# A change to a kernel

A Trainium2 kernel in Tile. Each change is traced through the code before it is run; then its result is given, and at the end why.

## The inputs

From the reference program:

~~~python
kernel_name = 'mk_gnn_preln_d1_gnn_r8_98e71b'
_drawn_inputs = setup_inputs
def setup_inputs(seed: int=0):
    np.random.seed(seed)
    _w = jnp.asarray
    def _rec_inputs():
        import jax
        import jax.numpy as jnp
        _gk = jax.random.key(seed)
        x = -0.0005121 + 1.001 * jax.random.normal(jax.random.fold_in(_gk, 1), (12500, 64), jnp.float32)
        _s = jax.random.randint(jax.random.fold_in(_gk, 2), (100000,), 0, 12500, jnp.int32)
        _d = jax.random.randint(jax.random.fold_in(_gk, 3), (100000,), 0, 12500, jnp.int32)
        _loop = jnp.arange(12500, dtype=jnp.int32)
        src = jnp.concatenate([_s, _d, _loop])
        dst = jnp.concatenate([_d, _s, _loop])
        _o = jnp.argsort(dst, stable=True)
        src = src[_o]
        dst = dst[_o]
        edge_weight1 = jax.random.uniform(jax.random.fold_in(_gk, 12), (212500, 1), jnp.float32, 0.0, 0.999999)
        return (x, src, dst, edge_weight1)
    x, src, dst, edge_weight1 = _rec_inputs()
    def _L0_gnn_setup():
        import jax, jax.numpy as jnp
        import numpy as np
        N_NODES = 6250
        N_EDGES = 100000
        NODE_NF = 64
        HIDDEN_NF = 128
        def _linear_params(key, fan_in, fan_out):
            kw, kb = jax.random.split(key)
            bound = 1.0 / np.sqrt(fan_in)
            W = jax.random.uniform(kw, (fan_in, fan_out), minval=-bound, maxval=bound, dtype=jnp.float32)
            b = jax.random.uniform(kb, (fan_out,), minval=-bound, maxval=bound, dtype=jnp.float32)
            return (W, b)
        key = jax.random.key(seed)
        ks = jax.random.split(key, 8)
        h = jax.random.normal(ks[0], (N_NODES, NODE_NF), dtype=jnp.float32)
        row = jax.random.randint(ks[1], (N_EDGES,), 0, N_NODES)
        col = jax.random.randint(ks[2], (N_EDGES,), 0, N_NODES)
        dist = jax.random.uniform(ks[3], (N_EDGES, 1), dtype=jnp.float32)
        eW1, eb1 = _linear_params(ks[4], 2 * NODE_NF + 1, HIDDEN_NF)
        eW2, eb2 = _linear_params(ks[5], HIDDEN_NF, HIDDEN_NF)
        nW1, nb1 = _linear_params(ks[6], HIDDEN_NF + NODE_NF, HIDDEN_NF)
        nW2, nb2 = _linear_params(ks[7], HIDDEN_NF, NODE_NF)
        return {'h': h, 'row': row, 'col': col, 'dist': dist, 'eW1': eW1, 'eb1': eb1, 'eW2': eW2, 'eb2': eb2, 'nW1': nW1, 'nb1': nb1, 'nW2': nW2, 'nb2': nb2}
    _L0_gnn_all = _L0_gnn_setup()
    _L0_gnn_in = {k: v for k, v in _L0_gnn_all.items() if k in ('eW1', 'eb1', 'eW2', 'eb2', 'nW1', 'nb1', 'nW2', 'nb2')}
    del _L0_gnn_all
    return {'x': x, 'src': src, 'dst': dst, 'edge_weight1': edge_weight1, 'L0_gnn_eW1': _L0_gnn_in['eW1'], 'L0_gnn_eb1': _L0_gnn_in['eb1'], 'L0_gnn_eW2': _L0_gnn_in['eW2'], 'L0_gnn_eb2': _L0_gnn_in['eb2'], 'L0_gnn_nW1': _L0_gnn_in['nW1'], 'L0_gnn_nb1': _L0_gnn_in['nb1'], 'L0_gnn_nW2': _L0_gnn_in['nW2'], 'L0_gnn_nb2': _L0_gnn_in['nb2']}
def setup_inputs(seed=0):
    import zlib
    import numpy as np
    out = dict(_drawn_inputs(seed))
    spreads = {}
    factors = {'edge_weight1': 43.543, 'L0_gnn_eb1': 2.706, 'L0_gnn_nb1': 4.602}
    for name, (base, spread) in spreads.items():
        noise = np.random.default_rng([zlib.crc32(name.encode()), seed]).standard_normal(out[name].shape)
        drawn = base * np.exp(spread * noise) if base else spread * noise
        out[name] = jnp.asarray(drawn.astype(out[name].dtype))
    for name, factor in factors.items():
        out[name] = (out[name] * factor).astype(out[name].dtype)
    return out
~~~

## The kernel

This version passes the check below. Parts that the changes do not touch are left out, as marked.

~~~python
import itertools
from contextlib import ExitStack
import concourse.bass as bass
import concourse.tile as tile
from concourse import mybir
from concourse._compat import with_exitstack
from concourse.masks import make_identity
F32 = mybir.dt.float32
F32R = mybir.dt.float32r
F16 = mybir.dt.float16
BF16 = mybir.dt.bfloat16
I32 = mybir.dt.int32
AF = mybir.ActivationFunctionType
OP = mybir.AluOpType
# ... lines 15 to 17 left out
P = 128
L = 125
WL = 60
STEP = 25
SPAN = 3 * STEP + WL
FEW = 12
HB = 64
BLK = 1024
HALF = BLK // 2
TB = BLK // P
PAIR = 2 * BLK
G = 4
W = 144
EPS = 1e-5
LEVELS = [(1, 18, 0), (1, 32, 0), (2, 57, 32), (2, 79, 96), (2, 100, 96), (2, 121, 128), (1, 133, 64), (1, 144, 64)]
LEVELS += [(1, 158, 32), (1, 168, 64), (1, 178, 96), (1, 188, 96), (1, 199, 64), (1, 208, 96)]
ENDS = [P * sum(n for n, _, _ in LEVELS[: w + 1]) for w in range(len(LEVELS))]
SURE = [end - spare for end, (_, _, spare) in zip(ENDS, LEVELS)]
ROWS = ENDS[-1]
CAP = ROWS // P
FIRST = 4
ZP, ZB = 96, 5
# ... lines 40 to 45 left out
def halves(ap):
    return ap.bitcast(F32R)
@with_exitstack
def tile_gnn(ctx: ExitStack, tc: tile.TileContext, x, src, dst, ew, eW1, eb1, eW2, eb2, nW1, nb1, nW2, nb2, out):
    nc = tc.nc
    N, D = x.shape
    H = eW2.shape[0]
    E = src.shape[0]
    assert D == 64 and H == P and N % L == 0
    NB = N // L
# ... lines 56 to 66 left out
    const = ctx.enter_context(tc.tile_pool(name="const", bufs=1))
# ... lines 68 to 74 left out
        for w, (_, _, spare) in enumerate(LEVELS)
        for r in range(SURE[w], ENDS[w], P)
        for B in range(0, NB // G, ZB)
# ... lines 78 to 80 left out
    def fill(w, B, r):
        part = quads[B : B + ZB, r * G * W : min(r + P, ENDS[w]) * G * W].rearrange("b (r n) -> r b n", r=ZP)
# ... lines 83 to 88 left out
        for part in (slice(0, 112), slice(112, L)):
            dma(to[part], of[part])
    CH = 12
    NE, EARLY, FIRST_PAIRS = 16, 30, 3
    x_rows = x.rearrange("(l b) d -> l b d", b=NB)
    feeding, listing = ExitStack(), ExitStack()
    fp = feeding.enter_context(tc.tile_pool(name="fp", bufs=3, side="right"))
    fp1 = feeding.enter_context(tc.tile_pool(name="fp1", bufs=1, side="right"))
    lp = listing.enter_context(tc.tile_pool(name="lists", bufs=1, side="right"))
    xss = [fp1.tile([P, CH, D], F32, name=f"xs{i}") for i in range(3)]
    x0 = lp.tile([P, NE, D], F32, name="x0")
    srcR = lp.tile([NP, PAIR], I32, name="srcR")
    NT = -(-NP // HB)
    dstR = lp.tile([P, NT, 2, HALF], I32, name="dstR")
    sf, t = (lp.tile([NP, PAIR], F32, name=n) for n in ("sf", "t"))
    f = lp.tile([P, NT, 2, HALF], F32, name="f")
    lo = lp.tile([P, NT, 2], F32, name="lo")
    ewR, ewH = (lp.tile([NP, PAIR], F32, name=n) for n in ("ewR", "ewH"))
    ident = const.tile([P, P], F32, name="ident")
    make_identity(nc, ident)
    part_i = const.tile([P, 1], I32, name="part_i")
    nc.gpsimd.iota(part_i, pattern=[[0, 1]], base=0, channel_multiplier=1)
    nodes_i = const.tile([P, L], I32, name="nodes_i")
    nc.gpsimd.iota(nodes_i, pattern=[[1, L]], base=1, channel_multiplier=0)
    diff = const.tile([P, P], I32, name="diff")
    nc.gpsimd.iota(diff, pattern=[[1, P]], base=0, channel_multiplier=-1)
    w1 = const.tile([P, 2, H], F32, name="w1")
    w1n = const.tile([P, H], F32, name="w1n")
# ... lines 117 to 119 left out
    NW = 3
    wins = [const.tile([P, 2, 2, 2, H], F32, name=f"win{i}") for i in range(NW)]
    sels = [const.tile([P, P], BF16, name=f"sel{i}") for i in range(NW)]
    nc.gpsimd.memset(wins[0], 0.0)
    nc.gpsimd.memset(srcR[96:NP, LAST:], N)
    nc.gpsimd.memset(ewR[96:NP, LAST:], 0.0)
    for a in range(2):
        for g in range(2):
            nc.gpsimd.memset(dstR[a * HB + HB // 2 : (a + 1) * HB, NT - 1, g], (a + 2 * g) * STEP)
    for win in wins[1:]:
        nc.gpsimd.memset(win, 0.0)
    vec = lambda v, lo_, n, m: bass.AP(tensor=v.tensor, offset=v.offset + lo_, ap=[[PAIR, n], [1, m]])
    MORE = LAST - BLK - HALF
    def load_x0(j0, j1):
        nc.sync.dma_start(x0[:, j0:j1], x[j0 * P : j1 * P, :].rearrange("(p j) d -> p j d", j=j1 - j0))
    def load_sources(h):
        at = h * BLK
        for p0, p1, n in ((0, 96, BLK), (96, NP - 1, BLK), (NP - 1, NP, min(BLK, LAST - at))):
            nc.sync.dma_start(srcR[p0:p1, at : at + n], vec(src, p0 * PAIR + at, p1 - p0, n))
    def load_weights():
        for p0, p1, n in ((0, 96, PAIR), (96, NP - 1, PAIR), (NP - 1, NP, LAST)):
            nc.sync.dma_start(ewR[p0:p1, :n], vec(ew, p0 * PAIR, p1 - p0, n))
    def load_destinations(T):
        n, end = min(HB, NP - T * HB), T == NT - 1
        for a in range(2):
            for g in range(2):
                at = g * BLK + a * HALF
                whole = n - (end and a == 1 and g == 1)
                nc.sync.dma_start(dstR[a * HB : a * HB + whole, T, g], vec(dst, T * HB * PAIR + at, whole, HALF))
        if end:
            at = HB + n - 1
            nc.sync.dma_start(dstR[at : at + 1, T, 1, :MORE], vec(dst, (NP - 1) * PAIR + BLK + HALF, 1, MORE))
            last = bass.AP(tensor=dst.tensor, offset=dst.offset + E - FEW, ap=[[PAD, 1], [0, PAD // FEW], [1, FEW]])
            nc.sync.dma_start(dstR[at : at + 1, T, 1, MORE:].rearrange("p (r e) -> p r e", e=FEW), last)
    three = lp.tile([3, H], F32, name="three")
    three2 = lp.tile([3, 2, H], F32, name="three2")
    ew0 = lp.tile([2 * 2, HALF], F32, name="ew0")
    ew0s = [lp.tile([2 * 2, HALF], F32, name=f"ew0{i}") for i in range(2)]
    nc.scalar.dma_start(three[0:2, :], rows_of(eW1[2 * D : 2 * D + 1, :], 2))
    nc.scalar.dma_start(three[2:3, :], rows_of(eb1, 1))
    nc.scalar.dma_start(ew0, bass.AP(tensor=ew.tensor, offset=ew.offset, ap=[[HALF, 4], [1, HALF]]))
    load_x0(0, G)
    load_destinations(0)
    load_sources(0)
    ones = const.tile([1, P], F32, name="ones")
    nc.vector.memset(ones, 1.0)
# ... lines 166 to 209 stand in the diff
    rowsD = const.tile([P, NT, 2, HALF], BF16, name="rowsD")
    tb0 = dram.tile([P * NE, 2 * H], F32, name="tb0")
    tb00 = dram.tile([P * G, 2 * H], F32, name="tb00")
    ta_buckets, tb_buckets = (t.rearrange("(l b) f -> l b f", b=NB) for t in (ta, tb))
    def product(s, hr, ps, tag, to):
        abs_ = []
        for a in range(2):
            half = slice(a * D, (a + 1) * D)
            ab = ps.tile([P, G // 2, H], F32, name="ab", tag=tag)
            for i in range(G // 2):
                nc.tensor.matmul(
                    ab[:, i], hr[half, i, :], w1[half, s, :], start=i == 0, stop=False, skip_group_check=True
                )
            abs_.append(ab)
        to = to.rearrange("l (i a) k h -> l a k i h", a=2)
        for a in range(2):
            nc.scalar.copy(halves(to[:, a, 0]), abs_[a])
        for a in range(2):
            nc.tensor.matmul(
                abs_[a], halves(less), halves(to[:, a, 0]), start=False, stop=True, skip_group_check=True
            )
        for a in range(2):
            nc.scalar.copy(halves(to[:, a, 1]), abs_[a])
    own = dram.tile([P, NB // G, G * L], F32, name="own")
# ... lines 234 to 244 stand in the diff
    w1g = const.tile([P, H], F32, name="w1g")
    w2n = const.tile([P, D], F32, name="w2n")
    nb1c = const.tile([P, 1], F32, name="nb1c")
    nb2b = const.tile([P, D], F32, name="nb2b")
    b2f = const.tile([P, G, H], F32, name="b2f")
    eb2r = b2f[0:1, 0, :]
    def later_weights():
        nc.sync.dma_start(b2f[0:1], bass.AP(tensor=eb2.tensor, offset=eb2.offset, ap=[[0, 1], [0, G], [1, H]]))
        nc.sync.dma_start(w2, eW2)
        nc.sync.dma_start(w1g, nW1[D:, :])
        nc.sync.dma_start(w2n, nW2)
        nc.sync.dma_start(nb1c, bass.AP(tensor=nb1.tensor, offset=nb1.offset, ap=[[1, P], [1, 1]]))
        nc.sync.dma_start(nb2b, rows_of(nb2, P))
        for a in range(2):
            nc.sync.dma_start(w1n[a * D : (a + 1) * D, :], nW1[:D, :])
    out_rows = out.rearrange("(l b) d -> l b d", b=NB)
    def nodes_in(B, sb):
        b = B * G
        xr = sb.tile([L, G, D], F32, name="xr")
        rows16(nc.sync.dma_start, xr, x_rows[:, b : b + G, :])
        nc.gpsimd.tensor_tensor(xr, xr, nb2b[:L, None, :].to_broadcast([L, G, D]), op=OP.add)
        zo = sb.tile([P, G * L], F32, name="zo")
        nc.sync.dma_start(zo, own[:, B, :])
        return xr, zo
    def nodes(B, xr, zo, ps, sb, tag, bank=None, then=()):
        b = B * G
        sums = aggT[:, b : b + G, :].rearrange("p t l -> p (t l)")
        zs = sb.tile([P, G, L], F32, name="zs")
# ... lines 273 to 276 left out
        else:
            z = ps.tile([P, G * L], F32, name="z", tag=tag)
            nc.tensor.matmul(z, w1g, sums, start=True, stop=True)
            nc.vector.tensor_tensor(zo, z, zo, op=OP.add)
            nc.scalar.activation(zsv, zo, AF.Silu, bias=nb1c)
        yield
        o = ps.tile([L, G, D], F32, name="o", tag=tag)
        for t in range(G):
            nc.tensor.matmul(o[:, t, :], zs[:, t, :], w2n, start=True, stop=True)
        yield
        os_ = sb.tile([L, G, D], F32, name="os")
        nc.vector.tensor_tensor(os_, o, xr, op=OP.add)
        for more in then:
            nc.vector.tensor_copy(bank, more())
        yield
        rows16(nc.sync.dma_start, out_rows[:, b : b + G, :], os_)
    NQ, NA, NO = 4, 3, 5
    ld = ctx.enter_context(tc.tile_pool(name="ld", bufs=3))
    wk = ctx.enter_context(tc.tile_pool(name="wk", bufs=2))
    cnt = ctx.enter_context(tc.tile_pool(name="cnt", bufs=1))
    qsp = ctx.enter_context(tc.tile_pool(name="qs", bufs=8))
    top = ctx.enter_context(tc.tile_pool(name="to", bufs=6))
    with work:
        mm = work.enter_context(tc.tile_pool(name="mm", bufs=4, space=PSUM))
        p2p = work.enter_context(tc.tile_pool(name="p2", bufs=2, space=PSUM))
        sgp = work.enter_context(tc.tile_pool(name="sg", bufs=1, space=PSUM))
        misc = sgp.tile([P, G * P], F32, name="misc")
# ... lines 304 to 316 stand in the diff
        def load_rows(s):
            if s < nblocks:
                p, g = s // 2, s % 2
                if g == 0:
                    for a in range(2):
                        at = a * HB + WL
                        nc.sync.dma_start(extras[p % 2][at : at + 2], ews[:, p, :, a])
        def spread(s):
            if s < nblocks:
                p, g = s // 2, s % 2
                bc = mm.tile([P, HALF], F32, name="bc", tag="mm")
                nc.tensor.matmul(bc, sels[p % NW], rowsD[:, p // HB, g], start=True, stop=True)
                lists[s] = bc
        def load(s, rows=True):
            if s < nblocks:
                p, g = s // 2, s % 2
                win = wins[p % NW]
                table, end = (tb0, NE * P) if s < EARLY else (tb, NB * P)
# ... lines 335 to 337 left out
                if g == 0:
                    of = identb[:, p % HB :: HB][:, :, None].to_broadcast([P, 2, HB])
                    nc.scalar.copy(sels[p % NW].rearrange("p (a m) -> p a m", a=2), of)
                    at = nc.sync.value_load(base_i[:, p : p + 1], min_val=0, max_val=end - SPAN)
                    for a in range(2):
                        rows = table[bass.ds(at, SPAN), :]
                        of = [[2 * H, WL], [4 * STEP * H, 2], [1, 2 * H]]
                        of = bass.AP(tensor=rows.tensor, offset=rows.offset + 2 * a * STEP * H, ap=of)
                        nc.sync.dma_start(win[a * HB : a * HB + WL, :, a].rearrange("p g k h -> p g (k h)"), of)
                blk[s] = [win[:, g], ld.tile([P, HALF], F32, name="pick")]
            if rows:
                load_rows(s + 1)
        def count(s):
            if s >= nblocks:
                return
            for _ in before_count.pop(s, ()):
                pass
            win, pick = blk[s]
            p, g = s // 2, s % 2
            def picked():
                bc = lists.pop(s)
                nc.vector.scalar_tensor_tensor(halves(pick), bc, same, extras[p % 2][:, g], op0=OP.is_equal, op1=OP.add)
            n = min(BLK, E - s * BLK)
            mine = bkt[:, g * TB : (g + 1) * TB, p]
            oh = cnt.tile([P, TB, NB], BF16, name="oh")
# ... lines 363 to 366 left out
            for k, m, at in shape:
                if k * m:
                    nc.vector.tensor_tensor(
                        oh[:k, at : at + m],
                        numbers[:k, None, :].to_broadcast([k, m, NB]),
                        mine[:k, at : at + m, None].to_broadcast([k, m, NB]),
# ... lines 373 to 375 left out
            with nc.allow_low_precision("whole numbers up to eight"):
                nc.vector.tensor_reduce(each, oh.rearrange("p t b -> p b t"), AX.X, OP.add)
            spread(s)
            yield
            if s:
                counted(s - 1)
            nc.tensor.matmul(upto, before, each, start=False, stop=True, skip_group_check=True)
            summed[s] = each
            picked()
            terms = cnt.tile([P, TB, NB + TB], F32, name="terms")
            alike = cnt.tile([P, TB, TB], BF16, name="alike")
            wide = [P, TB, TB]
            nc.vector.tensor_tensor(
                alike, mine[:, :, None].to_broadcast(wide), mine[:, None, :].to_broadcast(wide), op=OP.is_equal
# ... lines 390 to 395 left out
            to = top.tile([P, TB], I32, name="to")
# ... lines 397 to 399 left out
        def counted(s):
            nc.tensor.matmul(upto, since, summed.pop(s), start=False, stop=True, skip_group_check=True)
            limits = [(SURE[w] + 0.1, OP.is_gt) for w in ready_at if s + 1 == ready_at[w]]
# ... lines 403 to 423 left out
        def send(s):
            p, g = s // 2, s % 2
            win, pick = blk.pop(s)
# ... lines 427 to 431 left out
            for i in range(2):
# ... lines 433 to 444 left out
                same = [(slice(0, 2), 2)] if mine == [(2 * i, 2), (2 * i + 1, 2)] else [
                    (slice(t % 2, t % 2 + 1), k) for t, k in mine
                ]
                for ts, k in same:
                    nc.scalar.copy(qs[:, ts, :k, :H], qp[:, ts, :k, :])
                for ts, k in same:
                    at = places[:, i, ts, :k]
                    nc.scalar.copy(qs[:, ts, :k, H:], at[:, :, :, None].to_broadcast(list(at.shape) + [W - H]))
                for a in range(2):
                    for t in range(2 * i, 2 * i + 2):
# ... lines 455 to 464 left out
                        tc.declare_no_dep(ins, group="rows", reason="each edge has a row of its own")
                        tc.declare_no_dep(ins, group="loads", reason="loaded ranks were full before")
                        for w in filled:
                            if s < ready_at[w]:
                                tc.declare_no_dep(ins, group=f"fills{w}", reason="ranks before the empty slots")
# ... lines 470 to 474 left out
                yield
        last_rows = {}
        def send_all(s0, s1):
            for s in range(s0, s1):
                load(s + 2, s != 1)
                i, rest = divmod(s - FILL0, FILL_EACH)
                if rest == 0 and 0 <= i < len(fills):
                    fill(*fills[i])
                if s == 0:
                    for _ in send(s):
                        pass
                for j, _ in enumerate(itertools.zip_longest(send(s) if s else (), count(s + 1))):
# ... lines 487 to 489 left out
                    pending[needed[s]] -= j == PIECES - 1
                    yield
                if s + 1 == nblocks:
                    pending[needed[s]] -= 1
                    yield
        batches = [(w, B, n) for w, (n, _, _) in enumerate(LEVELS) for B in range(NB // G)]
        steps = [(w, B, n, g) for w, B, n in batches for g in range(n)]
        PIECES = 1 + TB // G
        pending = [needed.count(w) for w in range(len(LEVELS))]
        batch, st, fetched = {}, {}, []
        final = (len(LEVELS) - 1) * (NB // G)
        most = max(n for _, _, n in batches)
        def fetch(i):
            if i >= len(batches):
                return
            c, B, n = batches[i]
            assert not any(pending[: c + 1])
            at = B * G * ROWS + G * (ENDS[c] - n * P)
            qt = ld2.tile([P, G * most, W], F32, name="qt")
            ins = nc.sync.dma_start(
                qt[:, : G * n, :].rearrange("p j w -> p (j w)"),
                q[at : at + G * n * P, :].rearrange("(p j) w -> p (j w)", p=P),
            ).ins
            for later in range(c + 1, len(LEVELS)):
                tc.declare_no_dep(ins, group=f"rows{later}", reason="these ranks were full before")
# ... lines 515 to 522 stand in the diff
            c, B, n = batches[i]
            while B not in done_a:
                next(feed)
            a = lda.tile([P, G, 2 * H], F32, name="a")
            nc.sync.dma_start(a, ta_buckets[:, B * G : B * G + G])
            batch[c, B][1] = a
        def of(k):
            c, B, n, g = steps[k]
            return batch[c, B], [((g * G + t) % n * G + (g * G + t) // n, (g * G + t) // n) for t in range(G)]
        def s_turn(k):
            tops = st[k]["one"].rearrange("p g l -> p (g l)").bitcast(BF16)
            lr = mm.tile([L, G, P], F32, name="lr", tag="mm")
            for t in range(G):
                nc.tensor.matmul(lr[:, t, :], tops[:, 2 * t * L + 1 : 2 * (t + 1) * L : 2], identb, start=True, stop=True)
            st[k]["lr"] = lr
        def s_one_t(k):
            oneT = wk.tile([L, G, P], F32, name="oneT")
            nc.scalar.copy(halves(oneT), st[k].pop("lr"))
            st[k]["oneT"] = oneT
        def s_pt(k):
            (qt, a, _), tiles = of(k)
            oneT = st[k].pop("oneT")
            pt = mm.tile([P, G, P], F32, name="pt", tag="mm")
            for t, (j, _) in enumerate(tiles):
                nc.tensor.matmul(
                    pt[:, t, :], qt[:, j, :H], ident, is_transpose=True, start=t == 0, stop=False, skip_group_check=True
                )
            for b, same in itertools.groupby(range(G), lambda t: tiles[t][1]):
                same = list(same)
                cols = slice(same[0], same[-1] + 1)
                for i in range(2):
                    nc.tensor.matmul(
                        pt[:, cols, :],
                        halves(a[:L, b, i * H : (i + 1) * H]),
                        halves(oneT[:, cols, :]),
                        start=False,
                        stop=i == 1,
                        skip_group_check=True,
                    )
            e1 = wk.tile([P, G, P], F32, name="e1")
# ... lines 563 to 568 stand in the diff
                    fetched.append(0)
                    fetch(len(fetched) - 1)
                fetch_a(c * (NB // G) + B + NA)
        def s_one(k):
            (qt, _, _), tiles = of(k)
            c, B, n, g = steps[k]
            wide = [P, G // n, n, L]
            loc = qt[:, : G * n, H : H + 1].rearrange("p (j b) w -> p b j w", b=G)
            one = ones_.tile([P, G, L], F32, name="one")
            nc.vector.tensor_tensor(
                one.rearrange("p (b j) l -> p b j l", j=n),
                (spots if c < len(LEVELS) - 1 else nodes1)[:, None, None, :].to_broadcast(wide),
                loc[:, tiles[0][1] : tiles[0][1] + G // n].to_broadcast(wide),
# ... lines 582 to 584 left out
        def s_bias(k):
            p2 = p2p.tile([P, G, H], F32, name="p2")
            nc.scalar.copy(p2, b2f)
            st[k]["p2"] = p2
        def s_p2(k):
            e1, p2 = st[k].pop("e1"), st[k].pop("p2")
# ... lines 591 to 597 left out
        def s_seg(k):
            c, B, n, g = steps[k]
            item, tiles = of(k)
            if g == 0:
                item[2] = sgp.tile([P, G, L], F32, name="seg")
            e2, one = st[k].pop("e2"), st[k].pop("one")
            for t, (j, b) in enumerate(tiles):
                nc.tensor.matmul(item[2][:, b, :], e2[:, t, :], one[:, t, :], start=j < G, stop=j >= G * (n - 1))
        def s_add(k):
            c, B, n, g = steps[k]
            if g < n - 1:
                return
            v = aggT[:, B * G : B * G + G, :]
            seg = batch.pop((c, B))[2]
            if c == 0:
                nc.vector.tensor_copy(v, seg)
            else:
                nc.vector.tensor_tensor(v, v, seg, op=OP.add)
            if c == len(LEVELS) - 1:
                if B == 0:
                    nc.vector.tensor_copy(bank, node_in[0][1])
                then = [lambda: node_in[B + 1][1]] if B + 1 < NB // G else []
                tails.append(nodes(B, *node_in[B], mm, ndp[1], "mm", bank, then))
        tails, node_in = [], {}
# ... lines 622 to 625 left out
        def norm(xs, n):
            xs = xs[:, :n, :]
            wide = [P, n, D]
            mean = fp.tile([P, NE], F32, name="mean")[:, :n]
            nc.vector.tensor_reduce(mean, xs, AX.X, OP.add)
            nc.vector.tensor_scalar(mean, mean, 1.0 / D, None, op0=OP.mult)
            cen = fp1.tile([P, CH, D], F32, name="cen")[:, :n]
            nc.vector.tensor_tensor(cen, xs, mean[:, :, None].to_broadcast(wide), op=OP.subtract)
            nc.scalar.activation(xs, cen, AF.Square)
            yield
            var = fp.tile([P, NE], F32, name="var")[:, :n]
            nc.vector.tensor_reduce(var, xs, AX.X, OP.add)
            nc.vector.tensor_scalar(var, var, 1.0 / D, EPS, op0=OP.mult, op1=OP.add)
            nc.scalar.activation(var, var, AF.Sqrt)
            yield
# ... lines 641 to 671 left out
        def products(b0, g, xs):
# ... lines 673 to 680 left out
            for a in range(2):
                half = slice(a * D, (a + 1) * D)
                nc.tensor.matmul(zo[a], w1n[half, :], hr[half, :, :L], start=True, stop=True)
            for a in range(2):
                nc.scalar.copy(zos.rearrange("p (i a l) -> p i a l", a=2, l=L)[:, :, a], zo[a])
            yield
# ... lines 687 to 691 left out
            yield
            nc.sync.dma_start(tb_buckets[:, b : b + G, :], got.rearrange("p g k h -> p g (k h)"))
            done_b.append(b // G)
            yield
        def turns(todo, width):
            todo, doing = [x if type(x) is tuple else (None, x) for x in todo], []
            while todo or doing:
                if todo and len(doing) < width and (todo[0][0] is None or todo[0][0] in ready):
                    doing.append(todo.pop(0)[1])
                for d in list(doing):
                    if next(d, 0) == 0:
                        doing.remove(d)
                    else:
                        yield
        lim = lp.tile([P, NT], F32, name="lim")
        more = lp.tile([P, 1], F32, name="more")
        def limits():
            nc.vector.memset(lim, float(NB * P - SPAN))
            nc.vector.tensor_scalar(
                lim[:, 0:1], row[:, 0:1], EARLY / 2 - 0.5, float((NB - NE) * P), op0=OP.is_gt, op1=OP.mult
            )
            nc.vector.tensor_scalar(
                more, row[:, 0:1], FIRST_PAIRS - 0.5, float((NE - G) * P), op0=OP.is_gt, op1=OP.mult
            )
            nc.vector.scalar_tensor_tensor(lim[:, 0:1], lim[:, 0:1], float(G * P - SPAN), more, op0=OP.add, op1=OP.add)
        def destinations(T):
            firstf = fp.tile([P, 1], F32, name="firstf")
            nc.scalar.copy(firstf, dstR[:, T, 0, 0:1])
            first = mm.tile([P, 1], F32, name="first", tag="mm")
            nc.tensor.matmul(first, twice, firstf, start=True, stop=True)
            yield
# ... lines 723 to 725 left out
            nc.tensor.transpose(lot, base, ident)
            nc.vector.tensor_scalar(lo[:, T, 0:1], base, row[:, 1:2], None, op0=OP.add)
            nc.vector.tensor_scalar(lo[:, T, 1:2], lo[:, T, 0:1], float(2 * STEP), None, op0=OP.add)
            yield
            nc.scalar.copy(base_i[:, T * HB : (T + 1) * HB], lot[:, :HB])
            yield
            nc.scalar.copy(f[:, T], dstR[:, T])
            yield
            nc.vector.tensor_tensor(rowsD[:, T], f[:, T], lo[:, T, :, None].to_broadcast([P, 2, HALF]), op=OP.subtract)
            yield
        def sources(h):
            of = slice(h * BLK, (h + 1) * BLK)
            nc.scalar.copy(sf[:, of], srcR[:, of])
            yield
            nc.vector.tensor_scalar(t[:, of], sf[:, of], 0.5 - NB / 2, 1.0 / NB, op0=OP.add, op1=OP.mult)
            nc.vector.tensor_scalar(t[:, of], t[:, of], float(3 * 2**22), None, op0=OP.add)
            nc.vector.tensor_scalar(t[:, of], t[:, of], -float(3 * 2**22), None, op0=OP.add)
            yield
            nc.vector.scalar_tensor_tensor(sf[:, of], t[:, of], -float(NB), sf[:, of], op0=OP.mult, op1=OP.add)
            yield
            for v, to in ((t, locE), (sf, bkt)):
                for k0 in range(h * TB, (h + 1) * TB, 4):
                    tr = mm.tile([P, 4, NP], F32, name="tr", tag="mm")
                    for k in range(4):
                        nc.tensor.transpose(tr[:, k, :], v[:, (k0 + k) * P : (k0 + k + 1) * P], ident[:NP, :NP])
                    nc.scalar.add(to[:, k0 : k0 + 4, :], tr, 1.0 if to is locE else 0.0)
                    yield
        def first_weights():
            nc.scalar.copy(halves(ew0s[0]), ew0)
# ... lines 755 to 766 stand in the diff
        def checks():
            ends = lp.tile([P, 2, 2 * NT], F32, name="ends")
            fv, low = f.rearrange("p t g e -> p (t g) e"), lo.rearrange("p t g -> p (t g)")
            for i, (op, sign, limit) in enumerate(((OP.max, 1.0, WL - 0.5), (OP.min, -1.0, 0.5))):
                for j in range(2 * NT):
                    nc.vector.tensor_reduce(ends[:, i, j : j + 1], fv[:, j : j + 1, :], AX.X, op)
                    yield
                nc.vector.tensor_tensor(ends[:, i, :], ends[:, i, :], low, op=OP.subtract)
                nc.vector.tensor_scalar(ends[:, i, :], ends[:, i, :], sign, limit, op0=OP.mult, op1=OP.is_gt)
                yield
            nc.vector.tensor_reduce(bad[:, 0:1], ends.rearrange("p i g -> p (i g)"), AX.X, OP.max)
            yield
        def groups():
            starts = list(range(0, NB, CH))
            size = lambda b0: min(CH, NB - b0)
            of = [(b0, size(b0), xss[i % len(xss)]) for i, b0 in enumerate(starts)]
            todo = [loaded(*of[0]), loaded(*of[1]), normed(*of[0])]
            for i, b0 in enumerate(starts):
                if i + 2 < len(starts):
                    todo.append((b0, loaded(*of[i + 2])))
                todo += [(b0, products(b0, g, of[i][2])) for g in range(0, size(b0), G)]
                if i + 1 < len(starts):
                    todo.insert(len(todo) - size(b0) // G + 1, normed(*of[i + 1]))
            return todo
        done_a, done_b, ready = [], [], set()
        with listing:
            todo = groups()
            lists_, rows_, src0, src1 = destinations(0), norm(x0[:, :G], G), sources(0), sources(1)
# ... lines 795 to 832 stand in the diff
                nc.tensor.matmul(p2, ones, b2f[0:1], start=True, stop=True)
                nc.scalar.copy(b2f, p2)
        aggp = ctx.enter_context(tc.tile_pool(name="aggp", bufs=1))
        aggT = aggp.tile([P, NB, L], F32, name="aggT")
        ld2 = work.enter_context(tc.tile_pool(name="ld2", bufs=NQ))
        lda = work.enter_context(tc.tile_pool(name="lda", bufs=NA))
        ones_ = work.enter_context(tc.tile_pool(name="ones", bufs=NO))
        ndp = []
        pieces = send_all(2 * FIRST, nblocks)
        LEAD = 3 * PIECES
        total = PIECES * (nblocks - 2 * FIRST)
        goal_of = lambda w: min(PIECES * (LEVELS[w][1] - 2 * FIRST) + LEAD, total)
        for done in range(1, goal_of(0) + 1):
            next(pieces)
            for _ in range(3):
                next(feed, None)
        for i in range(NQ):
# ... lines 850 to 855 left out
        for w in range(1, len(LEVELS)):
            start = w * (NB // G) - (NQ if w < len(LEVELS) - 1 else 3)
            by = sum(x[2] for x in batches[: start + 1]) - 2
            marks.append((hooks * (by - first), goal_of(w)))
        opens = [PIECES * (end - 2 * FIRST) for _, end, _ in LEVELS]
# ... lines 861 to 863 left out
        at = 0
        ending = [(s_add, -2), (s_seg, -1), None, None, (s_add, -1), None, None]
        for k in range(first, len(steps) + 1):
            for s in turn if k < len(steps) else ending:
                if s is None:
                    w, _, n, g = steps[min(max(k, 0), len(steps) - 1)]
                    now = max(now, sent_by[opens[w]] + PLAN_FETCH) + PLAN_STEP[n] / hooks
                    while len(marks) > 1 and at >= marks[1][0]:
                        marks.pop(0)
                    (t0, n0), (t1, n1) = (marks * 2)[:2]
                    goal = n0 + (n1 - n0) * (at + 1 - t0) / max(t1 - t0, 1)
                    if ndp:
                        goal = n1 if at + 1 == t1 else n0
                    while done < total and (done + 1 <= goal + 0.001 or ndp and sent - now < PLAN_AHEAD):
                        next(pieces, None)
                        done += 1
                        now = max(now + PLAN_PIECE, sent - PLAN_ROOM)
                        sent = max(sent, now) + PLAN_SENT
                        sent_by[done] = sent
                    at += 1
# ... lines 884 to 890 stand in the diff
                else:
                    f, ahead = s
                    if 0 <= k + ahead < len(steps):
                        f(k + ahead)
        for t in tails:
            for _ in t:
                pass
    flag = nc.values_load(flag_i[0:1, 0:1], min_val=0, max_val=1000)
    with tc.If(flag > 0):
        general_sums(tc, N, E, NB, H, src, dst, ew, ta, tb, aggT, eW1[2 * D : 2 * D + 1, :], eb1, w2, ident, ones, eb2r, part)
        with tc.tile_pool(name="fin", bufs=2) as fin, tc.tile_pool(name="fps", bufs=4, space=PSUM) as fps:
            for B in range(NB // G):
                for _ in nodes(B, *nodes_in(B, fin), fps, fin, "fps"):
                    pass
def general_sums(tc, N, E, NB, H, src, dst, ew, ta, tb, aggT, w1d_row, eb1, w2, ident, ones, eb2r, part):
# ... lines 906 to 908 left out
    with ExitStack() as ctx:
        gd = ctx.enter_context(tc.tile_pool(name="gd", bufs=1, space=DRAM))
        gc = ctx.enter_context(tc.tile_pool(name="gc", bufs=1))
        gw = ctx.enter_context(tc.tile_pool(name="gw", bufs=1))
        gp = ctx.enter_context(tc.tile_pool(name="gp", bufs=1, space=PSUM))
# ... lines 914 to 920 left out
        nc.sync.dma_start(
            sums.rearrange("(p r) d -> p r d", r=NR), zero[:, None, :].to_broadcast([P, NR, H])
        )
        diff = gc.tile([P, P], I32, name="diff")
        nc.gpsimd.iota(diff, pattern=[[1, P]], base=0, channel_multiplier=-1)
        before = gc.tile([P, P], F32, name="before")
        nc.vector.tensor_scalar(before, diff, 0.0, None, op0=OP.is_lt)
        spare = gc.tile([P, 1], F32, name="spare")
        nc.vector.tensor_scalar(spare, part, float(N), None, op0=OP.add)
        def tile_of(at, n):
            col = lambda v: v[bass.ds(at, n)].rearrange("(p o) -> p o", o=1)
            si = gw.tile([P, 1], I32, name="si")
            nc.sync.dma_start(si[:n], col(src))
            di = gw.tile([P, 1], I32, name="di")
            nc.sync.dma_start(di[:n], col(dst))
            w = gw.tile([P, 1], F32, name="w")
            nc.sync.dma_start(w[:n], ew[bass.ds(at, n), :])
            pre = gw.tile([P, H], F32, name="gpre")
            nc.vector.tensor_scalar(pre[:n], w1d[:n], w[:n], None, op0=OP.mult)
            nc.vector.tensor_tensor(pre[:n], pre[:n], eb1b[:n], op=OP.add)
            for k, (idx, table) in enumerate(((si, ta[:]), (di, tb[:]))):
# ... lines 942 to 948 left out
                nc.vector.tensor_tensor(got[:n, :H], got[:n, :H], got[:n, H:], op=OP.add)
                nc.vector.tensor_tensor(pre[:n], pre[:n], got[:n, :H], op=OP.add)
# ... lines 951 to 953 left out
            nc.tensor.transpose(srow[:n, :n], sf[:n].to_broadcast([n, n]), ident[:n, :n])
            same = gw.tile([P, P], F32, name="same")
            nc.vector.tensor_tensor(same[:n, :n], srow[:n, :n], sf[:n].to_broadcast([n, n]), op=OP.is_equal)
            scr = gw.tile([P, P], F32, name="scr")
            nc.vector.tensor_tensor(scr[:n, :n], same[:n, :n], before[:n, :n], op=OP.mult)
# ... lines 959 to 976 left out
            add = gw.tile([P, H], F32, name="gadd")
# ... lines 978 to 1019 left out
~~~

## The check

Each version is built for the chip and then run in the instruction-level simulator with its race detector on. The run must end, and the outputs must be finite and agree with the reference within bounds. A version can fail by a data race, a semaphore race, a deadlock, NaN or inf, wrong values, a read of memory that it has not written, or a refusal by the build. The simulator fills memory that was never written with NaN and refuses most reads of bytes that still belong to an earlier tile. Tile gives a tile its slot at its first write; tiles of one tag take their slots in the order in which the code first writes them, while other ready work may be reordered; a deadlock over slots is found when the kernel is built.

## Change 1, to the kernel above

~~~diff
--- before.py
+++ after.py
@@ -166,44 +166,45 @@
     warm = const.tile([1, 1], F32, name="warm")
     nc.scalar.activation(warm, ones[:, 0:1], AF.Sqrt)
     none = const.tile([P, NB], BF16, name="none")
+    bad = const.tile([P, 2], F32, name="bad")
+    part, part1, same, plus = (const.tile([P, 1], F32, name=n) for n in ("part", "part1", "same", "plus"))
+    flag_i = const.tile([1, 1], I32, name="flag_i")
+    row = const.tile([P, 2], F32, name="row")
+    extras = [const.tile([P, 2, HALF], F32, name=f"extra{i}") for i in range(2)]
+    twice = lp.tile([P, P], F32, name="twice")
+    nodes1 = const.tile([P, L], F32, name="nodes1")
+    zone = const.tile([P, NB], F32, name="zone")
+    less = const.tile([P, P], F32, name="less")
+    identb, before, since = (const.tile([P, P], BF16, name=n) for n in ("identb", "before", "since"))
+    earlier = const.tile([P, TB, TB], BF16, name="earlier")
+    def extra_row(extra):
+        nc.scalar.copy(extra, plus[:, :, None].to_broadcast([P, 2, HALF]))
     nc.vector.memset(none, 0.0)
-    bad = const.tile([P, 2], F32, name="bad")
-    nc.vector.memset(bad, 0.0)
-    part = const.tile([P, 1], F32, name="part")
     nc.vector.tensor_copy(part, part_i)
-    flag_i = const.tile([1, 1], I32, name="flag_i")
-    same = const.tile([P, 1], F32, name="same")
-    plus = const.tile([P, 1], F32, name="plus")
     nc.vector.tensor_scalar(plus, part, HB - 0.5, None, op0=OP.is_gt)
     nc.vector.scalar_tensor_tensor(same, plus, -float(HB), part, op0=OP.mult, op1=OP.add)
-    row = const.tile([P, 2], F32, name="row")
     nc.vector.tensor_copy(row[:, 0:1], same)
     nc.vector.tensor_scalar(row[:, 1:2], plus, float(STEP), None, op0=OP.mult)
     nc.vector.tensor_scalar(plus, same, float(WL + 2), None, op0=OP.is_equal)
     nc.vector.scalar_tensor_tensor(same, plus, -1e6, same, op0=OP.mult, op1=OP.add)
-    extras = [const.tile([P, 2, HALF], F32, name=f"extra{i}") for i in range(2)]
-    for extra in extras:
-        nc.scalar.copy(extra, plus[:, :, None].to_broadcast([P, 2, HALF]))
-    twice = lp.tile([P, P], F32, name="twice")
-    nc.vector.tensor_copy(
-        twice.rearrange("k (a m) -> k a m", a=2), ident[:, None, :HB].to_broadcast([P, 2, HB])
-    )
-    nodes1 = const.tile([P, L], F32, name="nodes1")
-    nc.vector.tensor_copy(nodes1, nodes_i)
-    identb = const.tile([P, P], BF16, name="identb")
-    nc.vector.tensor_copy(identb, ident)
-    less = const.tile([P, P], F32, name="less")
-    nc.vector.tensor_scalar(halves(less), ident, -1.0, None, op0=OP.mult)
-    part1 = const.tile([P, 1], F32, name="part1")
-    nc.vector.tensor_scalar(part1, part, 1.0, None, op0=OP.add)
-    before = const.tile([P, P], BF16, name="before")
+    extra_row(extras[0])
     nc.vector.tensor_scalar(before, diff, 0.5, float(G), op0=OP.is_gt, op1=OP.mult)
-    since = const.tile([P, P], BF16, name="since")
-    nc.vector.tensor_scalar(since, diff, 0.5, float(G), op0=OP.is_lt, op1=OP.mult)
-    earlier = const.tile([P, TB, TB], BF16, name="earlier")
-    nc.vector.memset(earlier, 0.0)
-    for j in range(1, TB):
-        nc.vector.memset(earlier[:, j, :j], float(G))
+    def tables():
+        nc.vector.tensor_copy(
+            twice.rearrange("k (a m) -> k a m", a=2), ident[:, None, :HB].to_broadcast([P, 2, HB])
+        )
+        nc.vector.tensor_scalar(halves(less), ident, -1.0, None, op0=OP.mult)
+        yield
+        nc.vector.tensor_copy(identb, ident)
+        nc.vector.tensor_copy(nodes1, nodes_i)
+        yield
+        nc.vector.tensor_scalar(since, diff, 0.5, float(G), op0=OP.is_lt, op1=OP.mult)
+        nc.vector.memset(earlier, 0.0)
+        for j in range(1, TB):
+            nc.vector.memset(earlier[:, j, :j], float(G))
+        nc.vector.memset(bad, 0.0)
+        nc.vector.tensor_scalar(part1, part, 1.0, None, op0=OP.add)
+        yield
     ta = dram.tile([P * NB, 2 * H], F32, name="ta")
     tb = dram.tile([P * NB, 2 * H], F32, name="tb")
     ews = dram.tile([2, NP, 2, 2, HALF], F32, name="ews")
@@ -234,11 +235,10 @@
     bkt = const.tile([P, 2 * TB, NP], BF16, name="bkt")
     locE = const.tile([P, 2 * TB, NP], BF16, name="locE")
     base_i = const.tile([1, NT * HB], I32, name="base_i")
-    def last_rows_of(win, queue):
+    def last_rows_of(win):
         for a in range(2):
             at = a * HB + WL
-            for g in range(2):
-                queue.dma_start(win[at : at + 3, g, a], three2)
+            nc.gpsimd.dma_start(win[at : at + 3, :, a], three2[:, None].to_broadcast([3, 2, 2, H]))
     for xs in xss:
         nc.gpsimd.memset(xs, 0.0)
     w2 = const.tile([P, H], F32, name="w2")
@@ -304,13 +304,19 @@
         upto, numbers, spots = misc[:, :NB], misc[:, NB : 2 * NB], misc[:, 2 * NB : 2 * NB + L]
         bank = misc[:, : G * L]
         nc.tensor.matmul(misc, before, none[:, 0:1].to_broadcast([P, G * P]), start=True, stop=True)
-        nc.vector.tensor_scalar(numbers, nodes1[:, :NB], -1.0, None, op0=OP.add)
-        nc.vector.tensor_copy(spots, nodes1)
-        zone = const.tile([P, NB], F32, name="zone")
-        nc.vector.tensor_scalar(zone, nodes1[:, :NB], -(0.5 + G / 2), 1.0 / G, op0=OP.add, op1=OP.mult)
-        nc.vector.tensor_scalar(zone, zone, float(3 * 2**22), None, op0=OP.add)
-        nc.vector.tensor_scalar(zone, zone, -float(3 * 2**22), None, op0=OP.add)
-        nc.vector.scalar_tensor_tensor(zone, zone, float(ROWS * G - G), numbers, op0=OP.mult, op1=OP.add)
+        def zones():
+            nc.vector.tensor_scalar(numbers, nodes1[:, :NB], -1.0, None, op0=OP.add)
+            nc.vector.tensor_copy(spots, nodes1)
+            yield
+            yield from zone_steps()
+            nc.vector.tensor_copy(upto, zone)
+            yield
+        def zone_steps():
+            nc.vector.tensor_scalar(zone, nodes1[:, :NB], -(0.5 + G / 2), 1.0 / G, op0=OP.add, op1=OP.mult)
+            nc.vector.tensor_scalar(zone, zone, float(3 * 2**22), None, op0=OP.add)
+            nc.vector.tensor_scalar(zone, zone, -float(3 * 2**22), None, op0=OP.add)
+            nc.vector.scalar_tensor_tensor(zone, zone, float(ROWS * G - G), numbers, op0=OP.mult, op1=OP.add)
+            yield
         blk, lists, ranked, summed = {}, {}, {}, {}
         nblocks = -(-E // BLK)
         needed = [min(w for w, (_, end, _) in enumerate(LEVELS) if s < end) for s in range(nblocks)]
@@ -515,8 +521,6 @@
             tc.add_manual_dep(ins, last_rows[LEVELS[c][1] - 1].name, AFTER)
             tc.add_to_no_dep_group("loads", ins)
             batch[c, B] = [qt, None, None]
-            if c == len(LEVELS) - 1:
-                node_in[B] = nodes_in(B, ndp[0])
         def fetch_a(i):
             if i >= len(batches):
                 return
@@ -563,6 +567,8 @@
             nc.scalar.activation(e1, pt, AF.Silu)
             st[k]["e1"] = e1
             c, B, n, g = steps[k]
+            if c == len(LEVELS) - 1:
+                node_in[B] = nodes_in(B, ndp[0])
             if g == n - 1:
                 i = c * (NB // G) + B
                 while len(fetched) <= i + NQ and (len(fetched) < final or i + 3 >= final):
@@ -755,12 +761,12 @@
             yield
             nc.vector.tensor_tensor(ew0s[1], ew0, ew0s[0], op=OP.subtract)
             for i in range(2):
-                nc.scalar.dma_start(ews[i, 0].rearrange("g a e -> (g a) e"), ew0s[i])
+                nc.sync.dma_start(ews[i, 0].rearrange("g a e -> (g a) e"), ew0s[i])
             yield
         def edge_weights():
             nc.vector.tensor_tensor(ewR, ewR, ewH, op=OP.subtract)
             for i, v in enumerate((ewH, ewR)):
-                nc.scalar.dma_start(ews[i, 1:], v[1:].rearrange("p (g a e) -> p g a e", g=2, a=2))
+                nc.gpsimd.dma_start(ews[i, 1:], v[1:].rearrange("p (g a e) -> p g a e", g=2, a=2))
             load_rows(2)
             load_rows(4)
             yield
@@ -795,38 +801,53 @@
             made = [first_rows(g) for g in range(0, NE, G)]
             before_count = {1: src1, 2: edge_weights()}
             firstw = first_weights()
+            consts, zone_ = tables(), zones()
+            next(rows_)
+            next(consts)
+            next(lists_)
+            limits()
+            next(rows_)
+            next(firstw)
+            next(lists_)
+            next(rows_)
+            next(lists_)
+            next(src0)
+            next(made[0])
+            next(lists_)
             nc.vector.tensor_copy(halves(three2[:, 0, :]), three)
             nc.vector.tensor_tensor(three2[:, 1, :], three, three2[:, 0, :], op=OP.subtract)
-            last_rows_of(wins[0], nc.gpsimd)
-            limits()
-            order = [rows_, lists_, rows_, firstw, lists_, src0, rows_, made[0], src0, firstw, lists_, made[0], src0]
-            order += [lists_, made[0], lists_]
-            for part_ in order:
+            for win in wins:
+                last_rows_of(win)
+            for part_ in (src0, made[0], firstw, src0, consts, made[0]):
                 next(part_)
-            nc.vector.tensor_copy(upto, zone)
             load(0)
             load_rows(0)
             load(1, rows=False)
             load_sources(1)
-            load_weights()
+            for part_ in (lists_, zone_, zone_, zone_):
+                next(part_)
             for _ in src0:
                 pass
-            for _ in count(0):
+            extra_row(extras[1])
+            count0 = count(0)
+            next(count0)
+            next(consts)
+            for _ in count0:
                 pass
-            load_destinations(1)
-            load_x0(G, NE)
-            for _ in range(2):
-                list(todo.pop(0))
-            for win in wins[1:]:
-                last_rows_of(win, nc.sync)
-            later_weights()
-            rest = turns(todo, 3)
+            next(src1)
+            rest = turns(todo[2:], 3)
             feed = itertools.chain(norm(x0[:, G:], NE - G), turns(made[1:], 2), destinations(1))
-            feed = itertools.chain(feed, itertools.islice(rest, 40), checks(), rest)
+            feed = itertools.chain(feed, itertools.islice(rest, 36), checks(), rest)
             for i, _ in enumerate(send_all(0, 2 * FIRST)):
                 if i == 0:
+                    load_weights()
                     nc.scalar.copy(halves(ewH), ewR)
-                for _ in range(0 if i < PIECES else 2 if i < 2 * PIECES else 4):
+                    load_x0(G, NE)
+                    load_destinations(1)
+                    for part_ in todo[:2]:
+                        list(part_)
+                    later_weights()
+                for _ in range(0 if i < PIECES else 1 if i < 2 * PIECES else 2 if i < 3 * PIECES else 4):
                     next(feed, None)
             for _ in range(2):
                 p2 = p2p.tile([P, G, H], F32, name="p2")
@@ -884,7 +905,7 @@
                     for _ in range(2):
                         if not ndp and next(feed, 0) == 0:
                             feeding.close()
-                            for name, bufs in (("nd_in", NQ + 2), ("nd", 2)):
+                            for name, bufs in (("nd_in", NQ + 1), ("nd", 3)):
                                 ndp.append(work.enter_context(tc.tile_pool(name=name, bufs=bufs, side="right")))
                     if tails and next(tails[0], 0) == 0:
                         tails.pop(0)
~~~

### Trace

1. The diff in order.
- Constants: `bad`, `part`, `part1`, `same`, `plus`, `row`, `extras`, `twice`, `nodes1`, `zone`, `less`, `identb`, `before`, `since`, `earlier` are created together. Their writes are split between straight code, `extra_row`, the generator `tables()` (3 yields) and, for `zone`, `zones()`.
- `last_rows_of` makes one gpsimd DMA per half, with a broadcast of `three2`.
- `zones()` (3 yields) writes `numbers`, `spots`, `zone`, `upto` in the `misc` bank.
- `nodes_in` moves from `fetch` to the step that makes `e1`.
- `ews` writes move to the sync and gpsimd queues.
- The opening order is rewritten; `load_weights`, `load_x0`, `load_destinations(1)`, two `loaded` generators and `later_weights` move into `i == 0` of the first `send_all`. Feed rates fall; `islice` is 36, not 40.
- Pools: `nd_in` has NQ+1 = 5 buffers, `nd` 3.

2. Are the `tables()` values written before their readers? `next(consts)` emits `twice` and `less`, then the first `next(lists_)` runs `matmul(first, twice, firstf)`. `less` is read by `product`, first reached through `made[0]`, later. The second step (`identb`, `nodes1`) is in the tuple before `load(0)`, whose `sels` copy reads `identb`, and before `zone_`, which reads `nodes1`. The third comes after `next(count0)`; `since` is read by `counted`, called in `count` only `if s:`, so first from `count(1)`. The first part of `count(0)` prints only `numbers`, `mine`, `oh`, `each`. No printed line reads `part1`, and the `earlier` reader is not printed; both are written before the second part of `count(0)`.

3. `zones()` against PSUM. The three `next(zone_)` calls emit `numbers` and `spots`, then `zone`, then `upto`. All precede `next(count0)`. The Trainium skill (PSUM) says Vector writes leave the written bits alone. The `misc` matmul with `start=True` over all 512 columns is still emitted first and sets them, so `matmul(upto, before, each, start=False)` adds onto `zone`. Its operands `before` and `none` are written in the straight code.

4. Generator counts, old order against new. `rows_` 3 and 3. `lists_` 5 and 5 (four singles, one in the tuple with `zone_`). `firstw` 2 and 2. `src0` 3 and 3, then exhausted. `made[0]` 3 and 3. Order inside: `limits()` precedes the second `lists_`, the first place that could use `lim`; `row` is ready. `rows_` is at its third step before `made[0]`. `base_i` is made in the third `lists_`, before the `value_load`. `rowsD` is made in the fifth, before `spread(0)`. The second `firstw` step writes `ews[:, 0]` before `load_rows(0)`. Every producer therefore stands ahead.

5. Windows. `win[at:at+3, :, a]` of `[P,2,2,2,H]` is `[3,2,2,H]`; `three2[:, None]` is `[3,1,2,H]`, broadcast to the same shape. Rows 60 to 62 of each half do not meet the table DMA of rows 0 to 59. The `memset` of each win is emitted earlier, and `three2` is filled just before the loop. Both sides are F32, and a source may repeat per the Trainium skill's DMA page.

6. `extras[1]` and weights. `extra_row(extras[1])` reads `plus` after its last write and before any `load_rows(2)`. That call sits in `edge_weights`, run at `count(2)`, i.e. s = 1. `load(2, True)` at s = 0 calls `load_rows(3)`, g = 1, nothing. `load_weights` and the `ewH` copy are at i = 0; `edge_weights` is entered on the resumption after i = 2, so `ewR - ewH` reads written data. The tail of `ewR` was memset earlier. The gpsimd DMA is F32 to F32.

7. Does `tb0` exist when first read? `count` is iterated about PIECES = 1 + 8/4 = 3 times per s. `FIRST_PAIRS` = 3 with `tb00` suggests that pair 3, s = 6, is the first to need `tb0` (the selecting lines are left out). `load(6)` runs at s = 4, after i = 11. Feed steps by then: 0·3 + 1·3 + 2·3 + 4·3 = 21 (before: 30). Needed: `norm` 3, three `first_rows` of 3 each = 12 in all, taking the three-step count that the opening uses. 12 ≤ 21.

8. Do the `lp` readers finish before `with listing` ends? `send_all(0, 8)` gives 24 yields: feed steps 3 + 6 + 15·4 = 69. Needed: 3 + 9 + `destinations(1)` 5 + `islice` 36 + `checks` 11 (NP = 104, NT = 2, so 2·(4+1)+1) = 64. Slack 5; the old count was 68 of 78. Four-step `norm` and `first_rows` would give 68, still inside.

9. Does `tb` come late for `load(30)`, 9 feed steps fewer? Windows at s ≥ EARLY need every bucket group in `tb`. That load is at piece 60 of the second `send_all`; `goal_of(0)` = 3·10 + 9 = 39 pieces give 117 steps more, then hooks give up to 2 each, and `fetch_a` drives `next(feed)` until its bucket is in `done_a`. The product and load lines that decide the exact total are partly left out, so a residual risk remains here.

10. Feed contents. `todo[:2]` are plain generators and run at i = 0, when the feed takes 0 steps; `turns(todo[2:], 3)` copies the rest. `load_x0` precedes `norm(x0[:, G:])`, `load_destinations(1)` precedes `destinations(1)`, and `later_weights` writes `w1n` before `products` and `b2f` before its matmul after the loop. `load_sources(1)` precedes `next(src1)`, and `before_count` finishes it at `count(1)`.

11. PSUM slots, tag `mm`, 4 buffers. `sources` first takes `tr` at its fourth step, after `made[0]` is through; `lot` is read in the third `lists_`. `next(count0)` holds one `bc`; only `consts`, with no PSUM tile, and the `upto` matmul, into `misc`, come before `picked()`. No cycle appears.

12. `nodes_in`. The last level has n = 1, so one call per B. `ndp[0]` is needed later than before. In `s_add` at B = 0, `node_in[0]` exists since its own `e1` came earlier. `node_in[B + 1]` is read in the third stage of `nodes(B)`, some hooks after `s_add`. In the printed `ending`, `s_seg` of the next step stands between, and it pops `e2`, so its `e1` step is past. The `turn` list is left out. Five `nd_in` buffers replace six, but the prefetch of about NQ batches is gone, so fewer are alive. Space is unchanged: tiles of 1024 + 2000 bytes in both pools, 8 buffers before and after.

13. Weighing: no printed reader precedes its writer, no slot cycle was found, and operands are legal. The riskiest new access is the `tb0` read of `load(6)` under the slower feed, closed by 12 steps needed against 21 given. Second is `checks` inside `listing`, 64 against 69. The forecast is a pass, with doubt left on the unprinted feed totals for `tb` and the unprinted `turn`.

Verdict before the run: it passes the check (chance of passing: 82 in 100).

### Result

The version passed the check. It also gave the right result on a Trainium2 chip.

## Why change 1 passed

A near version read memory that it had not written, or went out of bounds:

~~~text
RuntimeError: Attempt to read data for sbuf tensor twice_146 (id: 48) accessed memory that's uninitialized
~~~

From that version to this one:

~~~diff
--- before.py
+++ after.py
@@ -804,6 +804,6 @@
             consts, zone_ = tables(), zones()
             next(rows_)
+            next(consts)
             next(lists_)
-            next(consts)
             limits()
             next(rows_)
@@ -825,5 +825,4 @@
             load(1, rows=False)
             load_sources(1)
-            load_weights()
             for part_ in (lists_, zone_, zone_, zone_):
                 next(part_)
@@ -842,4 +841,5 @@
             for i, _ in enumerate(send_all(0, 2 * FIRST)):
                 if i == 0:
+                    load_weights()
                     nc.scalar.copy(halves(ewH), ewR)
                     load_x0(G, NE)
~~~

The easiest place to break is `twice`. The change takes its fill out of straight code, where it stood ahead of every generator step, and puts it in the first step of `tables()`. Its printed reader, `nc.tensor.matmul(first, twice, firstf, start=True, stop=True)`, runs in the first step of `destinations(0)`, before that generator's first `yield`. So the first `next(consts)` must be traced ahead of the first `next(lists_)`, and here it is: `next(rows_)`, `next(consts)`, `next(lists_)`.

The near version has the last two swapped. Its matmul is traced while no write to `twice` has yet been issued. A fill traced afterwards cannot be that read's producer; it only has to follow the read. The message names this tile: `twice_146` "accessed memory that's uninitialized". The deciding rule is the message's, that this matmul's read of unwritten SBUF is refused, joined to the code order in which the generators are stepped.

The other values of `tables()` also precede their printed readers: `less` before `made[0]`, `identb` before `load(0)`, `nodes1` before `zone_`, `since` before `count(1)`. The lines that read `earlier` are left out. The passing run and the chip's right result agree with this.

The trace in hindsight. The forecast was right. Step 2 decided it: it puts `next(consts)` before "the first `next(lists_)`", the very order the near version reverses. At least two statements are false, though neither of these bears on the result: step 1 places `zone` in the `misc` bank, while `zone` is a `const` tile in SBUF, and step 2 says that the first part of `count(0)` prints only four names, while it also calls `spread(s)`, which reads `sels` and `rowsD`. The counts recompute: 21 feed steps against 12 needed, 69 against 64 with `NT` = 2, and 39 pieces giving 117. Step 13 ranked the `tb0` read as riskiest, while the near run failed on `twice`. Step 7 rested on left-out table selection, step 9 on left-out product and load lines, step 12 on the left-out `turn`; steps 7 and 8 inferred step counts for `norm` and `first_rows`. The pass settles the doubts of steps 9 and 12 for this version.

To carry over. When constant fills move from straight code into a generator stepped by hand, list for each filled tile the first step that reads it, and check that the filling `next` is called before that step's `next`.
